# A change to a kernel

A Trainium2 kernel in raw Bass. Each change is traced through the code before it is run; then its result is given, and at the end why.

## The inputs

From the reference program:

~~~python
kernel_name = 'mk_hybrid_d1_jaxref_r4_6a0e86'
~~~

The reference program's inputs, by name, type and shape:

~~~text
L0_attn_a_x: float32 [4, 1024, 256]
L0_attn_a_w_qkv: float32 [768, 256]
L0_attn_a_w_gated: float32 [256, 256]
L0_attn_a_w_proj: float32 [256, 256]
L0_attn_a_gn_weight: float32 [256]
L0_attn_a_gn_bias: float32 [256]
L0_attn_b_time_maa_x: float32 [256]
L0_attn_b_time_maa_wkvrg: float32 [5, 256]
L0_attn_b_tm_w1: float32 [256, 160]
L0_attn_b_tm_w2: float32 [5, 32, 256]
L0_attn_b_time_decay: float32 [256]
L0_attn_b_td_w1: float32 [256, 64]
L0_attn_b_td_w2: float32 [64, 256]
L0_attn_b_time_faaaa: float32 [16, 16]
L0_attn_b_Wr: float32 [256, 256]
L0_attn_b_Wk: float32 [256, 256]
L0_attn_b_Wv: float32 [256, 256]
L0_attn_b_Wg: float32 [256, 256]
L0_attn_b_Wo: float32 [256, 256]
L0_attn_b_ln_w: float32 [256]
L0_attn_b_ln_b: float32 [256]
L0_ffn_Wg: float32 [8, 256]
L0_ffn_bg: float32 [8]
L0_ffn_w1: float32 [8, 512, 256]
L0_ffn_w2: float32 [8, 256, 256]
~~~

## The kernel

This version passes the check below. Parts that the changes do not touch are left out, as marked.

~~~python
from contextlib import ExitStack
import concourse.bass as bass
from concourse import mybir
ALU = mybir.AluOpType
ACT = mybir.ActivationFunctionType
F32 = mybir.dt.float32
BF16 = mybir.dt.bfloat16
AX = mybir.AxisListType.X
P = 128
C = 256
KT = C // P
B, T = 4, 1024
# ... lines 13 to 17 left out
BANK = 512
# ... lines 19 to 21 left out
def moments(dve, stats, scratch, mean, vare, step, first, n):
    even, odd = stats[:, :, 0:3], stats[:, :, 3:6]
    total, apart, squares = scratch[:, 0, :], scratch[:, 1, :], scratch[:, 2, :]
    dve.tensor_tensor(total, even[:, :, 1], odd[:, :, 1], ALU.add).then_inc(step, 1)
    dve.tensor_tensor(apart, even[:, :, 1], odd[:, :, 1], ALU.subtract).then_inc(step, 1)
    dve.tensor_tensor(squares, even[:, :, 2], odd[:, :, 2], ALU.add).then_inc(step, 1)
# ... lines 28 to 36 left out
def retention(nc, held, semaphores, d, x, x_loaded, x_stats, w_split, home):
    with ExitStack() as ctx:
# ... lines 39 to 184 left out
        with nc.Block() as block:
# ... lines 186 to 276 left out
            def _(act):
# ... lines 278 to 316 left out
                def normed(b, n):
# ... lines 318 to 320 left out
                    for k in range(KT):
                        act.activation(ynorm[:, k, n * HALF:(n + 1) * HALF], yt[:, b % 2, k, n * HALF:(n + 1) * HALF],
                                       ACT.Identity, bias=gn_shift[:, k:k + 1], scale=gn_scale[:, k:k + 1]) \
# ... lines 324 to 347 left out
            def _(pe):
# ... lines 349 to 386 left out
                def gate(i):
                    pe.wait_ge(v_ready, (i + 1) * 3)
                    for m in range(KT):
                        for k in range(KT):
                            mm = pe.matmul(ps_g[:, m * P:(m + 1) * P], w_gate[:, k, m * P:(m + 1) * P], xnt[:, i % 2, k, :],
                                           start=(k == 0), stop=(k == KT - 1))
                    mm.then_inc(gate_in_psum, 1)
# ... lines 394 to 464 left out
                for i in range(TILES):
# ... lines 466 to 482 left out
                    gate(i)
# ... lines 484 to 705 left out
def experts(nc, held, semaphores, used, d, x, ln_stats, w_split, name, xn_rows, y_rows, xs_loaded, ys_stored, home, weight, rec_loaded, first_rows, out=None):
    with ExitStack() as ctx:
# ... lines 708 to 861 left out
        with nc.Block() as block:
# ... lines 863 to 1119 left out
            def _(dve):
# ... lines 1121 to 1277 left out
                def gate(n, u):
                    dve.wait_ge(silu_ready, n + 1)
                    dve.tensor_tensor(act_in[:, u % 2, :], silu_g[:, u % 2, :], ps_h[:, u % 2, FF:2 * FF], ALU.mult) \
                        .then_inc(act_ready, 1)
# ... lines 1282 to 1292 left out
                def turn_of_loop(turn):
                    for n in range(turn * UNROLL, min((turn + 1) * UNROLL, NTILES)):
                        gate(n, n % UNROLL)
# ... lines 1296 to 1339 left out
TC = 512
CT = TC // P
CPB = T // TC
CHUNKS = B * CPB
def recurrence(nc, held, semaphores, used, d, x, x_stats, y_rows, home, weight, rec_loaded, first_rows, name="rec"):
    with ExitStack() as ctx:
# ... lines 1346 to 1364 left out
        ident, mean_m, same_head, earlier = const("ident"), const("head_mean"), const("same_head"), const("earlier")
# ... lines 1366 to 1372 left out
        eps = sb("eps", [P, 1])
# ... lines 1374 to 1411 left out
        square = sb("square", [P, KT, TC])
        hidden = square[:, 0, :]
        hidden_g = square[0:2 * LORA, 1, :]
        silu_g = sb("silu_g", [P, KT, TC])
        k_rows = silu_g[:].rearrange("p k t -> p (k t)").rearrange("p (i c) -> p i c", i=CT)
        core = ps("core", [P, 4, BANK])
        Y0, U0 = 2 * KT * SUB, 2 * KT * SUB + 2 * SUB
        even = ps("even", [P, KT, BANK])
        odd = ps("odd", [P, KT, BANK])
        even_columns = even[:].rearrange("p k t -> p (k t)")
# ... lines 1422 to 1441 left out
        mix_scaled = sem("mix_scaled")
# ... lines 1443 to 1479 left out
        var_in_psum = sem("var_in_psum")
        log_ready = sem("log_ready")
# ... lines 1482 to 1489 left out
        W_1, W_0, V_0, V_1, K_0, R_0, K_1, R_1, G_0, G_1 = range(1, 11)
        MIXES = 10
# ... lines 1492 to 1510 left out
        with nc.Block() as block:
            @block.sync
            def _(sp):
                for s in used:
                    sp.sem_clear(s)
                for c in range(1, CHUNKS):
# ... lines 1517 to 1521 left out
                sp.wait_ge(ys_loaded, (CHUNKS - 1) * 32)
# ... lines 1523 to 1526 left out
            def _(pool):
# ... lines 1528 to 1542 left out
                def add_token(c, position, tile, kt):
                    pool.wait_ge(mix_scaled, c * MIXES + position)
# ... lines 1545 to 1572 left out
                for n in range(-2, CHUNKS + 1):
                    now, ahead, behind = 0 <= n < CHUNKS, 0 <= n + 1 < CHUNKS, n >= 1
                    if behind:
                        sum_y(n - 1)
                    if now:
                        carry(n)
                    if ahead:
                        add_token(n + 1, W_1, mixed["w"], 1)
                        add_token(n + 1, W_0, mixed["w"], 0)
                        add_token(n + 1, V_0, mixed["v"], 0)
                        add_token(n + 1, V_1, mixed["v"], 1)
                    if now:
                        add_near_1(n)
                    if ahead:
                        add_token(n + 1, K_0, mixed["k"], 0)
                        add_token(n + 1, R_0, mixed["r"], 0)
                    if now:
                        add_near_23(n)
                    if ahead:
                        add_token(n + 1, K_1, mixed["k"], 1)
                        add_token(n + 1, R_1, mixed["r"], 1)
                        add_token(n + 1, G_0, mixed_g[(n + 1) % 2], 0)
                        add_token(n + 1, G_1, mixed_g[(n + 1) % 2], 1)
                    if n == -2:
                        rstd_of_first(0)
                        rstd_of_first(1)
                        pool.memset(eps[:], EPS).then_inc(zeroed, 1)
# ... lines 1600 to 1602 left out
                    elif n + 2 < CHUNKS:
                        rstd_of(n + 2)
            @block.scalar
            def _(act):
                def norm(c):
                    if c >= 1:
                        act.wait_ge(ln_rstd, 2 * c)
                    for i in range(CT):
                        if c == 0:
                            act.wait_ge(first_rstd, 2 * (2 * i // CT + 1))
                        act.activation(xn[:, i, :], x[:, c * CT + i, :], ACT.Identity, bias=offset[:, i:i + 1],
                                       scale=rstd[:, i:i + 1]).then_inc(xn_ready, 1)
                def tokens(c):
                    last = no_token[:] if c % CPB == 0 else xnt[:, :, TC:TC + 1]
                    if c > 0:
                        act.wait_ge(mix_ready, c * MIXES)
# ... lines 1619 to 1624 left out
                    act.activation(xnt[:, :, 1:TC + 1].rearrange("p k (i t) -> p i k t", i=2),
                                   even[:].rearrange("p i (k t) -> p i k t", k=KT), ACT.Copy).then_inc(xnt_ready, 1)
                def hidden_out(c):
                    act.wait_ge(hidden_in_psum, c + 1)
                    if c >= 2:
                        act.wait_ge(normed, (c - 1) * KT)
                    act.activation(hidden, odd[:, 0, :], ACT.Tanh).then_inc(hidden_ready, 1)
                    act.activation(hidden_g, odd[0:2 * LORA, 1, :], ACT.Tanh).then_inc(hidden_ready, 1)
                def hidden_d_out(c):
                    act.wait_ge(d_in_psum, c + 1)
                    act.activation(hidden_d[:], odd[:, 0, :], ACT.Tanh).then_inc(hidden_d_ready, 1)
                def decay_of(c):
                    act.wait_ge(decay_in_psum, c + 1)
                    if c > 0:
                        act.wait_ge(chain, (c - 1) * CHAIN + R2)
                    for kt in range(KT):
                        act.activation(w[1][:, kt, :], even[:, kt, :], ACT.Exp, bias=decay[:, kt:kt + 1]) \
                            .then_inc(decay_out, 1)
                    act.wait_ge(decay_out, (c + 1) * KT)
                    act.activation(w[1][:], w[1][:], ACT.Exp, scale=-1.0).then_inc(decay_ready, 1)
                def k_out(c):
                    act.wait_ge(k_in_psum, (c + 1) * KT)
                    act.activation(k[:], even[:], ACT.Copy).then_inc(k_ready, 1)
                def r_out(c):
                    act.wait_ge(r_in_psum, c + 1)
                    act.activation(r[:], even[:], ACT.Copy).then_inc(r_ready, 1)
                def v_out(c):
                    act.wait_ge(v_in_psum, c + 1)
                    act.activation(v[:].rearrange("p i c -> p (i c)"), odd_columns, ACT.Copy).then_inc(v_ready, 1)
                def v_heads_out(c):
                    act.wait_ge(v_ready, c * 2 + 1)
                    act.activation(own_columns(v_flat, 0, CT * NH),
                                   v[:].rearrange("p i (n two e) -> p (i n) two e", two=2, e=HD), ACT.Copy).then_inc(v_ready, 1)
                def vt_out(c):
                    act.wait_ge(vt_in_psum, c + 1)
                    act.activation(vt[:].rearrange("p k (h t) -> p (k h) t", h=2), core[:, :, 0:Y0], ACT.Copy).then_inc(vt_ready, 1)
                def silu(c, kt):
                    act.wait_ge(g_in_psum, c * KT + kt + 1)
                    act.wait_ge(u_in_psum, c + 1)
                    act.activation(silu_g[:, kt, :], odd[:, kt, :], ACT.Silu).then_inc(silu_ready, 1)
                def square_out(c):
                    act.wait_ge(y_summed, (c + 1) * KT)
                    if c >= 1:
                        act.wait_ge(normed, c * KT)
                    if c + 1 < CHUNKS:
# ... lines 1670 to 1679 stand in the diff
                def k8_rest(c):
                    act.wait_ge(chain, c * CHAIN + K4)
                    copy(c, blocks(k_8, 4)[:, :, 1, :], blocks(k, 4)[:, :, 1, :])
                def k12_rest(c):
                    copy(c, blocks(k_12, 8)[:, :, 1, 0:4], blocks(k, 8)[:, :, 1, 0:4])
                def k16_rest(c):
                    act.wait_ge(chain, c * CHAIN + K8)
                    act.wait_ge(k_copied, c * COPIES + K8_REST)
                    copy(c, blocks(k_16, 8)[:, :, 1, :], blocks(k_8, 8)[:, :, 1, :])
                sixteens_of_64 = k_16[:].rearrange("p k (b s i) -> p (k b) s i", s=4, i=16)
                def k32_rest(c):
                    act.wait_ge(chain, c * CHAIN + K16)
                    act.wait_ge(k_copied, c * COPIES + K16_REST)
                    copy(c, k_32[:].rearrange("p k b i -> p (k b) i")[:, :, 16:32], sixteens_of_64[:, :, 1, :])
                def k64_rest(c):
                    copy(c, k_64[:].rearrange("p k (b s i) -> p (k b) s i", s=4, i=16)[:, :, 3, :], sixteens_of_64[:, :, 3, :])
                def parted(into, source):
                    for e in range(HEADS):
                        act.activation(into(e), source, ACT.Copy, scale=one_of[:, e:e + 1]).then_inc(r_parted, 1)
                def r4_parted(c):
                    act.wait_ge(chain, c * CHAIN + R4)
                    parted(lambda e: r_4p[:, :, e, :, :], r[:].rearrange("p k (b i) -> p k b i", i=16)[:, :, :, 4:16])
                def r16_parted(c):
                    act.wait_ge(chain, c * CHAIN + R16)
                    parted(lambda e: r_16p[:, :, e, :, :], r[:].rearrange("p k (b two i) -> p k b two i", two=2, i=16)[:, :, :, 1, :])
                def r32_parted(c):
                    act.wait_ge(chain, c * CHAIN + R32)
                    parted(lambda e: r_32p[:, :, e, :, :], r[:].rearrange("p k (b two i) -> p k b two i", two=2, i=32)[:, :, :, 1, :])
                def mult_out(c):
                    act.wait_ge(chain, c * CHAIN + W64)
                    if c == 0:
                        act.wait_ge(zeroed, N_ZEROED)
                    else:
                        act.wait_ge(state_ready, c)
                    act.activation(s_mult[:, :, :, 1:SPC + 1], w[64][:].unsqueeze(2).to_broadcast([P, KT, PAIR, SPC]), ACT.Copy) \
                        .then_inc(s_mult_ready, 1)
                def k_rows_out(c):
                    act.wait_ge(k_rows_in_psum, c + 1)
                    if c >= 1:
                        act.wait_ge(gated, c * KT)
                    act.activation(k_rows.rearrange("p i c -> p (i c)"), even_columns, ACT.Copy).then_inc(k_rows_ready, 1)
                def y_raw(c, i):
                    act.wait_ge(y_in_psum, c * CT + i + 1)
                    if i < 2:
                        act.wait_ge(probs_ready, c * CT + i + 3)
                    if i == 0 and c > 0:
                        act.wait_ge(out_in_psum, c)
                    own = slice(Y0 + i % 2 * SUB, Y0 + i % 2 * SUB + SUB)
                    act.activation(y[:, :, i * P:(i + 1) * P].rearrange("p k (h t) -> p h k t", h=2),
# ... lines 1729 to 1738 stand in the diff
                        y_raw(n - 1, 3)
                    if now:
                        r_out(n)
                    if behind:
                        square_out(n - 1)
                        silu(n - 1, 0)
                        silu(n - 1, 1)
                        act.preload_act_table_set("natural_log_exp_and_others")
                    if ahead:
                        tokens(n + 1)
                    if now:
                        v_out(n)
                        k8_rest(n)
                    if behind:
                        if n == 1:
                            act.wait_ge(zeroed, N_ZEROED)
                        log(n - 1)
                    if now:
                        vt_out(n)
                    if behind:
                        root(n - 1)
                    if now:
                        r4_parted(n)
                    if ahead:
                        if n == -1:
                            act.wait_ge(rec_loaded, 32)
                        act.preload_act_table_set("exp_and_others")
                    if now:
                        k12_rest(n)
                    if ahead:
                        hidden_out(n + 1)
                    if now:
                        k16_rest(n)
                        r16_parted(n)
                        k32_rest(n)
                        r32_parted(n)
                        k64_rest(n)
                        k_rows_out(n)
                        v_heads_out(n)
                    if now:
                        mult_out(n)
                    if ahead:
                        hidden_d_out(n + 1)
                    if now:
                        y_raw(n, 0)
                    if ahead:
                        decay_of(n + 1)
                    if now:
# ... lines 1787 to 1789 left out
            def _(pe):
                def rows_of(g):
                    return slice(g * PAIR, (g + 1) * PAIR)
                def transpose_x(c):
# ... lines 1794 to 1796 left out
                    for i in range(CT):
                        if c == 0:
                            pe.wait_ge(xn_ready, i + 1)
                        for kt in range(KT):
                            mm = pe.transpose(even[:, i // 2, kt * C + i % 2 * P:kt * C + i % 2 * P + P],
                                              xn[:, i, kt * P:(kt + 1) * P], ident[:])
                    mm.then_inc(xt_in_psum, 1)
                def linear(bank, weights, source, columns):
                    for kt in range(KT):
                        mm = pe.matmul(bank, weights[:, kt, columns], source[:, kt, :], start=(kt == 0), stop=(kt == KT - 1))
                    return mm
                def hiddens(c):
                    if c == 0:
                        pe.wait_ge(xnt_ready, 1)
                        keep_going(odd[:, 1, :], 14)
                    pe.wait_ge(mixed_x_ready, (c + 1) * KT)
                    if c >= 1:
                        pe.wait_ge(v_ready, (c - 1) * 2 + 1)
                    linear(odd[:, 0, :], tm_w1, mixed["w"], slice(0, P))
                    linear(odd[0:2 * LORA, 1, :], tm_w1, mixed["w"], slice(P, P + 2 * LORA)).then_inc(hidden_in_psum, 1)
                def deltas(into, first, kt):
                    for f in (first, first + 1):
                        mm = pe.matmul(into[:, f - first, :], tm_w2[LORA * f:LORA * (f + 1), kt * P:(kt + 1) * P],
                                       hidden[LORA * f:LORA * (f + 1), :], start=True, stop=True)
                    mm.then_inc(delta_in_psum, 1)
                def deltas_wv_1(c):
                    if c >= 1:
                        pe.wait_ge(near_v, c * 4)
                    pe.wait_ge(hidden_ready, c * 2 + 2)
                    deltas(odd, 0, 1)
                def deltas_wv_0(c):
                    if c >= 2:
                        pe.wait_ge(x_added, c - 1)
                    elif c == 1:
                        pe.wait_ge(near_v, 2)
                    else:
                        pe.wait_ge(xnt_ready, 1)
                    deltas(even, 0, 0)
                def deltas_kr_0(c):
                    pe.wait_ge(mix_scaled, c * MIXES + V_1)
                    deltas(odd, 2, 0)
                def deltas_kr_1(c):
                    if c >= 1:
                        pe.wait_ge(k_rows_ready, c)
                    else:
                        pe.wait_ge(mix_scaled, V_0)
# ... lines 1843 to 1860 stand in the diff
                def keys(c, m):
                    if m == 0:
                        pe.wait_ge(mix_ready, c * MIXES + K_1)
                        pe.wait_ge(decay_out, (c + 1) * KT)
                    linear(even[:, m, :], w_of["k"], mixed["k"], slice(m * P, (m + 1) * P)).then_inc(k_in_psum, 1)
                def receptances(c):
                    pe.wait_ge(mix_ready, c * MIXES + R_1)
                    pe.wait_ge(k_ready, c + 1)
                    for m in range(KT):
                        mm = linear(even[:, m, :], w_of["r"], mixed["r"], slice(m * P, (m + 1) * P))
                    mm.then_inc(r_in_psum, 1)
                def values(c):
                    pe.wait_ge(mix_ready, c * MIXES + V_1)
                    if c == 0:
                        pe.wait_ge(w_v_centred, 1)
                        pe.wait_ge(mix_scaled, G_1)
                    else:
                        pe.wait_ge(silu_ready, c * KT)
                    for i in range(CT):
                        for kt in range(KT):
                            mm = pe.matmul(odd[:, i // 2, i % 2 * C:(i % 2 + 1) * C], mixed["v"][:, kt, i * P:(i + 1) * P],
                                           w_of["v"][:, kt, :], start=(kt == 0), stop=(kt == KT - 1))
                    mm.then_inc(v_in_psum, 1)
                def transpose_v(c):
                    pe.wait_ge(v_ready, c * 2 + 1)
                    if c == 0:
                        pe.wait_ge(core_zeroed, 1)
                    else:
                        pe.wait_ge(y_out, c * CT)
                    for i in range(CT):
                        for kt in range(KT):
                            mm = pe.transpose(core[:, 2 * kt + i // 2, i % 2 * P:i % 2 * P + P], v[:, i, kt * P:(kt + 1) * P],
                                              ident[:])
                    mm.then_inc(vt_in_psum, 1)
                def gate(c, kt):
                    pe.wait_ge(mix_ready, c * MIXES + G_1)
                    if c + 1 < CHUNKS:
                        pe.wait_ge(mix_scaled, (c + 1) * MIXES + G_1)
                    else:
                        pe.wait_ge(near_v, c * 4 + 4)
# ... lines 1901 to 1911 stand in the diff
                    for kt in range(KT):
                        mm = pe.matmul(into[:, kt, 0:3 * FOURS], same_head[:], source[:, kt, :, :], start=True, stop=True)
                    mm.then_inc(near_in_psum, 1)
                def near_1_sum(c):
                    pe.wait_ge(chain, c * CHAIN + NEAR_1)
                    pe.wait_ge(near_v, c * 4 + 1)
                    near(c, even, near_1)
                def near_23_sum(c):
                    pe.wait_ge(chain, c * CHAIN + NEAR_3)
                    if c + 1 < CHUNKS:
                        pe.wait_ge(hidden_ready, (c + 2) * 2)
                    else:
                        pe.wait_ge(v_ready, c * 2 + 1)
                    near(c, odd, near_23)
                def scores_of(g, kt):
                    return core[:, KT * g + kt, 0:Y0].rearrange("p (e t) -> p e t", e=HEADS)
                def channels_of(g):
                    return slice(g * OWN, (g + 1) * OWN)
                def scores_by_4(c, i):
                    if i == 0:
                        pe.wait_ge(vt_ready, c + 1)
                    else:
                        pe.wait_ge(probs_ready, c * CT + i)
                    if i == 2:
                        pe.wait_ge(u_masked, (c + 1) * 2)
                    if i == 3:
                        pe.wait_ge(y_out, c * CT + 1)
                    pe.wait_ge(chain, c * CHAIN + K12)
                    pe.wait_ge(k_copied, c * COPIES + K12_REST)
                    pe.wait_ge(r_parted, c * PARTS + HEADS)
                    for kt in range(KT):
                        for n, keys_to in ((1, k), (2, k_8), (3, k_12)):
                            for h in range(2):
                                first = i * P + h * SUB
                                for g in range(P // OWN):
                                    into = scores_of(g, kt)[h * SUB:(h + 1) * SUB].rearrange("p e (b q j) -> p e b q j", q=4, j=4)
                                    pe.matmul(into[:, :, :, n, :], keys_to[channels_of(g), kt, first:first + SUB],
                                              r_4p[channels_of(g), kt, :, first // 16:first // 16 + 4, (n - 1) * 4:n * 4],
                                              start=True, stop=True)
                def scores_by_16(c, i):
                    pe.wait_ge(k_copied, c * COPIES + K16_REST)
                    pe.wait_ge(r_parted, c * PARTS + 2 * HEADS)
                    for kt in range(KT):
                        for h in range(2):
                            for half in range(2):
                                first = i * P + h * SUB + half * 32
                                rows = slice(h * SUB + half * 32, h * SUB + half * 32 + 16)
                                for g in range(P // OWN):
                                    pe.matmul(scores_of(g, kt)[rows, :, half * 32 + 16:half * 32 + 32],
                                              k_16[channels_of(g), kt, first:first + 16], r_16p[channels_of(g), kt, :, first // 32, :],
                                              start=True, stop=True)
                def scores_by_32(c, i):
                    pe.wait_ge(k_copied, c * COPIES + K32_REST)
                    pe.wait_ge(chain, c * CHAIN + K32)
                    pe.wait_ge(r_parted, c * PARTS + PARTS)
                    for kt in range(KT):
                        for h in range(2):
                            for g in range(P // OWN):
                                mm = pe.matmul(scores_of(g, kt)[h * SUB:h * SUB + 32, :, 32:64], k_32[channels_of(g), kt, 2 * i + h, :],
                                               r_32p[channels_of(g), kt, :, 2 * i + h, :], start=True, stop=True)
                    mm.then_inc(score_in_psum, 1)
# ... lines 1973 to 1983 stand in the diff
                    mm.then_inc(k_rows_in_psum, 1)
                def additions(c):
                    pe.wait_ge(k_rows_ready, c + 1)
                    pe.wait_ge(score_in_psum, c * CT + 2)
                    for i in range(CT):
                        for kt in range(KT):
                            for h in range(2):
                                rows = slice(h * SUB, (h + 1) * SUB)
                                for g in range(GROUPS):
                                    own = slice(kt * P + g * PAIR, kt * P + (g + 1) * PAIR)
                                    mm = pe.matmul(core[rows_of(g), KT * h + kt, U0 + i * PAIR:U0 + (i + 1) * PAIR],
                                                   k_rows[rows, i, own], v[rows, i, own], start=True, stop=True)
                    mm.then_inc(u_in_psum, 1)
                def outputs(c, i):
                    pe.wait_ge(state_ready, c + 1)
                    pe.wait_ge(chain, c * CHAIN + R64)
                    pe.wait_ge(v_ready, (c + 1) * 2)
                    if i < 2:
                        pe.wait_ge(score_in_psum, c * CT + i + 3)
                    else:
                        pe.wait_ge(probs_ready, c * CT + CT)
                        pe.wait_ge(y_out, c * CT + i)
                    own_y = slice(Y0 + i % 2 * SUB, Y0 + i % 2 * SUB + SUB)
                    for e in range(2):
                        for kt in range(KT):
                            for h in range(2):
                                rows = slice(h * SUB, (h + 1) * SUB)
                                for g in range(GROUPS):
                                    pe.matmul(core[rows_of(g), KT * h + kt, own_y],
                                              v_heads[rows, i, kt * HPT + 2 * g + e, :],
                                              probs[rows, i % 2, KT * (g // 2) + kt, g % 2 * 2 + e, :],
                                              start=(e == 0), stop=False)
                    for h in range(2):
                        for kt in range(KT):
                            for g in range(GROUPS):
                                mm = pe.matmul(core[rows_of(g), KT * h + kt, own_y], state[rows_of(g), kt, :, 2 * i + h],
                                               r[rows_of(g), kt, i * P + h * SUB:i * P + (h + 1) * SUB], start=False, stop=True)
                    mm.then_inc(y_in_psum, 1)
                def variance(c):
                    pe.wait_ge(square_ready, c + 1)
                    if c + 2 < CHUNKS:
                        pe.wait_ge(xnt_ready, c + 3)
                    elif c + 1 < CHUNKS:
                        pe.wait_ge(r_ready, CHUNKS)
# ... lines 2028 to 2035 stand in the diff
                        pe.wait_ge(y_rstd_ready, CHUNKS)
                        keep_going(odd[:, 0, :], 13)
                    pe.wait_ge(gated, (c + 1) * KT)
# ... lines 2039 to 2045 stand in the diff
                                           w_of["o"][:, kt, :], start=(kt == 0), stop=(kt == KT - 1))
                        if c + 1 == CHUNKS and i == CT // 2 - 1:
                            mm.then_inc(half_in_psum, 1)
                    mm.then_inc(out_in_psum, 1)
                def keep_going(into, times):
                    for _ in range(times):
                        pe.transpose(into[:, 0:P], ident[:], ident[:])
                pe.wait_ge(rec_loaded, 32)
                for n in range(-2, CHUNKS + 1):
                    now, ahead, behind = 0 <= n < CHUNKS, 0 <= n + 1 < CHUNKS, n >= 1
                    if now:
                        values(n)
                    if behind:
                        variance(n - 1)
                    if now:
                        transpose_v(n)
                        near_0(n)
                    if ahead:
                        hiddens(n + 1)
                    if now:
                        near_1_sum(n)
                        scores_by_4(n, 0)
                        near_23_sum(n)
                    if behind:
                        output(n - 1)
                    if now:
                        scores_by_16(n, 0)
                        scores_by_32(n, 0)
                    if ahead:
                        deltas_wv_1(n + 1)
                        deltas_wv_0(n + 1)
                    if now:
                        scores_by_4(n, 1)
                        scores_by_16(n, 1)
                        transpose_k(n)
                        scores_by_32(n, 1)
                    if ahead:
                        deltas_kr_0(n + 1)
                    if now:
                        additions(n)
                    if ahead:
                        hidden_decay(n + 1)
                    if now:
                        scores_by_4(n, 2)
                        scores_by_16(n, 2)
                        scores_by_32(n, 2)
                    if ahead:
                        deltas_kr_1(n + 1)
                    if now:
                        outputs(n, 0)
                    if ahead:
                        deltas_g(n + 1)
                        decays(n + 1)
                    if now:
# ... lines 2100 to 2118 stand in the diff
            @block.vector
            def _(dve):
                def step(op):
                    op.then_inc(chain, 1)
                def after(c, position):
                    dve.wait_ge(chain, c * CHAIN + position)
                def decay_product(c, n):
                    if n == 1:
                        dve.wait_ge(decay_ready, c + 1)
                    else:
                        after(c, {2: W2, 4: W4, 8: W8, 16: W16, 32: W32}[n])
                    if n == 32 and c >= 1:
                        dve.wait_ge(s_mult_ready, c)
                    pairs = products(n)
                    step(dve.tensor_tensor(w[2 * n][:].rearrange("p k b -> p (k b)"), pairs[:, :, 0], pairs[:, :, 1], ALU.mult))
                def near_products(c):
                    dve.wait_ge(r_ready, c + 1)
                    dve.wait_ge(k_ready, c + 1)
                    if c >= 1:
                        dve.wait_ge(y_summed, c * KT)
                        dve.wait_ge(near_added, c * 3)
                    for kt in range(KT):
                        step(dve.scalar_tensor_tensor(y_near[:, kt, :], r[:, kt, :], bonus[:, kt:kt + 1], k[:, kt, :],
                                                      ALU.mult, ALU.mult))
                    step(dve.tensor_tensor(near_1[:].rearrange("p k b i -> p (k b) i"), fours(r)[:, :, 1:4], fours(k)[:, :, 0:3],
                                           ALU.mult))
                def to_twos(c):
                    after(c, NEAR_1)
                    step(dve.tensor_tensor(blocks(k, 1)[:, :, 0, :], blocks(k, 1)[:, :, 0, :], of_blocks(products(1)[:, :, 1], 1),
                                           ALU.mult))
                    step(dve.tensor_tensor(blocks(r, 1)[:, :, 1, :], blocks(r, 1)[:, :, 1, :], of_blocks(products(1)[:, :, 0], 1),
                                           ALU.mult))
                    pairs = near_23[:].rearrange("p k b i -> p (k b) i")
                    after(c, K2)
                    step(dve.tensor_tensor(pairs[:, :, 0:1], fours(r)[:, :, 2:3], fours(k)[:, :, 0:1], ALU.mult))
                    after(c, R2)
                    step(dve.tensor_tensor(pairs[:, :, 1:3], fours(r)[:, :, 3:4].to_broadcast([P, KT * FOURS, 2]),
                                           fours(k)[:, :, 0:2], ALU.mult))
                def raise_r(c, n):
                    own = blocks(r, n)[:, :, 1, :]
                    step(dve.tensor_tensor(own, own, of_blocks(products(n)[:, :, 0], n), ALU.mult))
# ... lines 2160 to 2205 left out
                def times_v_0(c):
                    dve.wait_ge(vt_ready, c + 1)
                    dve.wait_ge(near_in_psum, c * 3 + 1)
                    dve.tensor_tensor(y_near[:], even[:], vt[:], ALU.mult).then_inc(near_v, 1)
                def times_v_1(c):
                    dve.wait_ge(near_in_psum, c * 3 + 2)
                    dve.tensor_tensor(near_1[:], even[:, :, 0:3 * FOURS].rearrange("p k (b i) -> p k b i", i=3),
# ... lines 2213 to 2221 left out
                def token_shift(c):
                    dve.wait_ge(xnt_ready, c + 1)
                    if c >= 1:
                        dve.wait_ge(mix_scaled, c * MIXES)
# ... lines 2226 to 2233 left out
                def mix(c, f, kt, bank):
                    i = maa_of[f]
                    tile = mixed_g[c % 2] if f == "g" else mixed[f]
                    dve.scalar_tensor_tensor(tile[:, kt, :], bank, maa[:, i, kt:kt + 1], sx[:, kt, :], ALU.add, ALU.mult) \
                        .then_inc(mix_scaled, 1)
                def mix_wv(c):
# ... lines 2240 to 2244 left out
                    mix(c, "w", 0, even[:, 0, :])
                    mix(c, "v", 0, even[:, 1, :])
                    mix(c, "v", 1, odd[:, 1, :])
                def mix_kr(c, kt):
# ... lines 2249 to 2251 left out
                    bank = (odd, even)[kt]
# ... lines 2253 to 2284 left out
                def norm_y(c):
                    dve.wait_ge(y_summed, (c + 1) * KT)
                    dve.wait_ge(y_rstd_ready, c + 1)
                    for kt in range(KT):
                        dve.scalar_tensor_tensor(y[:, kt, :], y[:, kt, :], ln_w[:, kt:kt + 1], square[:, kt, :], ALU.mult, ALU.mult) \
# ... lines 2290 to 2296 left out
                def last_out(c, h):
# ... lines 2298 to 2303 left out
                    dve.tensor_tensor(half, half, even[:, h, :], ALU.add).then_inc(x_added, 1)
# ... lines 2305 to 2315 left out
                def add_ys(c, part):
                    if part == 0:
                        dve.wait_ge(ys_loaded, c * 32)
                    tile = (xn, second_y)[part // 2]
                    for i in range(part % 2 * CT // 2, (part % 2 + 1) * CT // 2):
                        own = x[:, c * CT + i, :]
                        share = weight[:, part // 2, c * CT + i:c * CT + i + 1]
                        if part >= 2:
                            dve.wait_ge(ys_added, c * 2 * CT + i + 1)
                        dve.scalar_tensor_tensor(own, tile[:, i, :], share, own, ALU.mult, ALU.add).then_inc(ys_added, 1)
# ... lines 2326 to 2367 left out
                for n in range(-1, CHUNKS + 1):
                    now, ahead, behind = 0 <= n < CHUNKS, 0 <= n + 1 < CHUNKS, n >= 1
                    then = n + 2 < CHUNKS
                    if now:
# ... lines 2372 to 2375 left out
                    if ahead:
                        token_shift(n + 1)
                    if now:
                        to_fours(n)
                        if then:
                            add_ys(n + 2, 0)
                        k_to_eights(n)
                    if ahead:
                        mix_x(n + 1)
                    if n == -1:
                        add_ys(n + 2, 0)
                    if now:
                        k_to_twelves(n)
                        k_to_sixteens(n)
                        times_v_0(n)
                    if behind:
                        norm_y(n - 1)
                    if now:
                        r_to_eights(n)
                    if behind:
                        gate_y(n - 1)
                    if now:
                        r_to_sixteens(n)
                    if then:
                        add_ys(n + 2, 1)
                    if now:
                        times_v_1(n)
                        decay_product(n, 8)
                        decay_product(n, 16)
                        k_to_32(n)
                        r_to_32(n)
                        times_v_23(n)
                        k_to_64(n)
                    if n == CHUNKS:
                        last_out(n - 1, 0)
                        last_out(n - 1, 1)
                    elif behind:
                        add_out(n - 1)
                    if now:
                        mask(n, 0)
                    if ahead:
                        mix_wv(n + 1)
# ... lines 2418 to 2430 stand in the diff
                        mask(n, 2)
                    if ahead:
                        mix_g(n + 1)
                    if then:
                        add_ys(n + 2, 3)
                        stats_of_x(n + 2, 0)
                    if now:
                        mask(n, 3)
                    if then:
                        stats_of_x(n + 2, 1)
                    if ahead:
                        decay_product(n + 1, 1)
                    if then:
                        moments_of_x(n + 2)
                    if behind and n < CHUNKS:
                        stats_of_out(n - 1)
                dve.wait_ge(x_stats_ready, TILES)
def _shape_constants():
    import numpy as np
    f = np.float32
    half = np.arange(0, HD, 2, dtype=f)
    inv_freq = (f(1.0) / f(10000.0) ** (half / f(HD))).astype(f)
    t = np.arange(T, dtype=f)
    freqs = np.repeat((t[:, None] * inv_freq[None, :]).astype(f), 2, axis=1)
    scale_vec = (half + f(0.4 * HD)) / f(1.4 * HD)
    power = (t - T // 2) / f(512.0)
    scale = np.repeat(scale_vec[None, :].astype(np.float64) ** power[:, None], 2, axis=1)
    cos, sin = np.cos(freqs).astype(np.float64), np.sin(freqs).astype(np.float64)
    sin[:, 0::2] *= -1.0
    gamma = (f(1.0) - f(2.0) ** (f(-5.0) - np.arange(NH, dtype=f))).astype(np.float64)
    decay = gamma[None, :, None] ** np.arange(T, dtype=np.float64)[:, None, None]
    both = []
    for wave in (cos, sin):
        q = decay * (wave * scale)[:, None, :] * HD ** -0.5
        k = (wave / scale)[:, None, :] / decay
        table = np.concatenate([q.reshape(T, C), k.reshape(T, C)], axis=1)
        both.append(np.ascontiguousarray(table.reshape(TPB, P, 2 * C).transpose(1, 0, 2)).astype(f))
    i = np.arange(P)
    head = i // HD
    same = (head[:, None] == head[None, :]).astype(f)
    out = {
# ... lines 2472 to 2573 left out
~~~

## The check

Each version is built for the chip and then run in the instruction-level simulator with its race detector on. The run must end, and the outputs must be finite and agree with the reference within bounds. A version can fail by a data race, a semaphore race, a deadlock, NaN or inf, wrong values, a read of memory that it has not written, or a refusal by the build. The simulator fills memory that was never written with NaN and refuses most reads of bytes that still belong to an earlier tile.

## Change 1, to the kernel above

~~~diff
--- before.py
+++ after.py
@@ -1670,10 +1670,11 @@
                         act.wait_ge(delta_in_psum, (c + 2) * 5)
                     act.activation(square[:], y[:], ACT.Square).then_inc(square_ready, 1)
                 def log(c):
-                    act.wait_ge(var_in_psum, c + 1)
-                    act.activation(square[:], even[:], ACT.Ln, bias=eps[:]).then_inc(log_ready, 1)
+                    for kt in range(KT):
+                        act.wait_ge(var_in_psum, c * KT + kt + 1)
+                        act.activation(square[:, kt, :], even[:, kt, :], ACT.Ln, bias=eps[:]).then_inc(log_ready, 1)
                 def root(c):
-                    act.wait_ge(log_ready, c + 1)
+                    act.wait_ge(log_ready, (c + 1) * KT)
                     act.activation(square[:], square[:], ACT.Exp, scale=-0.5).then_inc(y_rstd_ready, 1)
                 def copy(c, into, source):
                     act.activation(into, source, ACT.Copy).then_inc(k_copied, 1)
@@ -1729,10 +1730,10 @@
                                    core[:, :, own].rearrange("p (h k) t -> p h k t", k=KT), ACT.Copy).then_inc(y_out, 1)
                 for n in range(-2, CHUNKS + 1):
                     now, ahead, behind = 0 <= n < CHUNKS, 0 <= n + 1 < CHUNKS, n >= 1
+                    if now:
+                        k_out(n)
                     if behind:
                         y_raw(n - 1, 2)
-                    if now:
-                        k_out(n)
                     if ahead:
                         norm(n + 1)
                     if behind:
@@ -1843,18 +1844,19 @@
                     deltas(even, 2, 1)
                 def deltas_g(c):
                     pe.wait_ge(hidden_d_ready, c + 1)
+                    pe.wait_ge(mix_scaled, c * MIXES + R_0)
                     for kt in range(KT):
                         mm = pe.matmul(odd[:, kt, :], tm_w2_g[LORA * kt:LORA * (kt + 1), kt * P:(kt + 1) * P],
                                        hidden_g[LORA * kt:LORA * (kt + 1), :], start=True, stop=True)
                     mm.then_inc(delta_in_psum, 1)
                 def hidden_decay(c):
                     pe.wait_ge(mix_ready, c * MIXES + W_0)
-                    pe.wait_ge(mix_scaled, c * MIXES + R_0)
+                    pe.wait_ge(mix_scaled, c * MIXES + K_0)
                     linear(odd[:, 0, :], td_w1, mixed["w"], slice(0, P)).then_inc(d_in_psum, 1)
                 def decays(c):
                     pe.wait_ge(hidden_d_ready, c + 1)
-                    pe.wait_ge(mix_scaled, c * MIXES + R_1)
                     for kt in range(KT):
+                        pe.wait_ge(mix_scaled, c * MIXES + (K_1, R_1)[kt])
                         own = slice(kt * LORA_D, (kt + 1) * LORA_D)
                         mm = pe.matmul(even[:, kt, :], td_w2[own, kt * P:(kt + 1) * P], hidden_d[own, :], start=True, stop=True)
                     mm.then_inc(decay_in_psum, 1)
@@ -1901,11 +1903,11 @@
                     linear(odd[:, kt, :], w_of["g"], mixed_g[c % 2], slice(kt * P, (kt + 1) * P)).then_inc(g_in_psum, 1)
                 def near_0(c):
                     pe.wait_ge(chain, c * CHAIN + NEAR_0B)
-                    if c >= 1:
-                        pe.wait_ge(log_ready, c)
-                    else:
+                    if c == 0:
                         pe.wait_ge(xnt_ready, min(2, CHUNKS))
                     for kt in range(KT):
+                        if c >= 1:
+                            pe.wait_ge(log_ready, (c - 1) * KT + kt + 1)
                         mm = pe.matmul(even[:, kt, :], same_head[:], y_near[:, kt, :], start=True, stop=True)
                     mm.then_inc(near_in_psum, 1)
                 def near(c, into, source):
@@ -1973,11 +1975,11 @@
                 def transpose_k(c):
                     pe.wait_ge(chain, c * CHAIN + K64B)
                     pe.wait_ge(k_copied, c * COPIES + K64_REST)
-                    if c + 1 < CHUNKS:
-                        pe.wait_ge(mix_scaled, (c + 1) * MIXES + V_0)
-                    else:
+                    if c + 1 == CHUNKS:
                         pe.wait_ge(x_added, c)
                     for i in range(CT):
+                        if c + 1 < CHUNKS and i % 2 == 0:
+                            pe.wait_ge(mix_scaled, (c + 1) * MIXES + (W_0, V_0)[i // 2])
                         for kt in range(KT):
                             mm = pe.transpose(even[:, i // 2, i % 2 * C + kt * P:i % 2 * C + (kt + 1) * P],
                                               k_64[:, kt, i * P:(i + 1) * P], ident[:])
@@ -2028,8 +2030,7 @@
                     else:
                         pe.wait_ge(k_rows_ready, CHUNKS)
                     for kt in range(KT):
-                        mm = pe.matmul(even[:, kt, :], mean_m[:], square[:, kt, :], start=True, stop=True)
-                    mm.then_inc(var_in_psum, 1)
+                        pe.matmul(even[:, kt, :], mean_m[:], square[:, kt, :], start=True, stop=True).then_inc(var_in_psum, 1)
                 def output(c):
                     if c + 1 == CHUNKS:
                         pe.wait_ge(silu_ready, CHUNKS * KT)
@@ -2039,7 +2040,7 @@
                     if c + 1 < CHUNKS:
                         pe.wait_ge(near_v, (c + 1) * 4 + 2)
                     else:
-                        pe.wait_ge(log_ready, c + 1)
+                        pe.wait_ge(log_ready, (c + 1) * KT)
                     for i in range(CT):
                         for kt in range(KT):
                             mm = pe.matmul(even[:, i // 2, i % 2 * C:(i % 2 + 1) * C], y[:, kt, i * P:(i + 1) * P],
@@ -2100,19 +2101,19 @@
                         scores_by_4(n, 3)
                         scores_by_16(n, 3)
                         scores_by_32(n, 3)
+                    if ahead:
+                        keys(n + 1, 0)
+                    if now:
                         outputs(n, 1)
                     if ahead:
-                        keys(n + 1, 0)
+                        keys(n + 1, 1)
                     if now:
                         outputs(n, 2)
-                    if ahead:
-                        keys(n + 1, 1)
-                    if now:
+                        gate(n, 0)
                         outputs(n, 3)
                     if ahead:
                         receptances(n + 1)
                     if now:
-                        gate(n, 0)
                         gate(n, 1)
                     if n + 2 < CHUNKS:
                         transpose_x(n + 2)
@@ -2418,13 +2419,13 @@
                     if now:
                         decay_product(n, 32)
                         r_to_64(n)
+                    if then:
+                        add_ys(n + 2, 2)
                     if ahead:
                         mix_kr(n + 1, 0)
                     if now:
                         mask(n, 1)
                         states(n)
-                    if then:
-                        add_ys(n + 2, 2)
                     if ahead:
                         mix_kr(n + 1, 1)
                     if now:
~~~

### Trace

1. Hunks in order.
- `log`: two activations, one per `kt`, on `even[:, kt]` and `square[:, kt]`, counting `var_in_psum` and `log_ready` by KT. `root` waits for `(c + 1) * KT`.
- ACT loop: `k_out(n)` moves ahead of `y_raw(n - 1, 2)`.
- `deltas_g` gains a wait on `R_0`. `hidden_decay` waits for `K_0`. `decays` waits for K_1, then R_1.
- `near_0`: `log_ready` wait per `kt`.
- `transpose_k`: W_0 before i=0, V_0 before i=2.
- `variance`: an increment per matmul. `output`: last-chunk wait rescaled.
- PE loop: `keys` earlier, and `gate(n, 0)` ahead of `outputs(n, 3)`.
- DVE loop: `add_ys(n + 2, 2)` ahead of `mix_kr(n + 1, 0)`.

2. Counts of `var_in_psum` and `log_ready`. Per chunk, PE posts 2 and ACT posts 2. Chunk 0: log waits 1, 2; root waits 2. Chunk 3: log waits 7, 8; root waits 8. Chunk 7: 15, 16; root 16. `near_0(c)` waits `(c - 1) * KT + kt + 1`: c=1 gives 1, 2; c=7 gives 13, 14. The last `output` waits 16. All printed users are rescaled. Each semaphore's printed increments come from one engine. An unseen user in the omitted lines cannot be judged.

3. Does log kt=0 overwrite `square` while the second variance matmul still reads it? That matmul reads `square[:, 1, :]`, and log kt=0 writes `square[:, 0, :]`, so the bytes are disjoint. Log kt=1 waits for the second increment. In PSUM, `even` is [P, 2, 512] fp32, so each kt is one 2 KiB bank. PE writes bank 1 while ACT reads bank 0, and the Trainium skill's PSUM page counts only the same bank and quadrant as a collision.

4. `near_0(n)` kt=0 writes bank 0 after log kt=0 has read it, and kt=1 waits for log kt=1. `near_in_psum` is raised on the last matmul, so `times_v_0` sees both. PE issues variance(n-1) before near_0(n), and ACT's log needs nothing from near_0. There is no cycle here.

5. `hidden_decay(c)` writes `odd[:, 0, :]`. Its previous contents are `deltas(odd, 2, 0)`: f=2 (k) in bank 0, f=3 (r) in bank 1. Position K_0=5 precedes R_0=6, so the k mix has read bank 0 at count 5. The bank 1 reader R_0 may still run beside it, in another bank. ACT's `hidden_d_out` also reads only bank 0.

6. `deltas_g(c)` writes both odd banks. Bank 0's reader is tanh, closed by `hidden_d_ready`; bank 1's reader is R_0, closed by the new `pe.wait_ge(mix_scaled, c * MIXES + R_0)`. This is the wait that moved out of `hidden_decay`. The body of `mix_kr` is partly left out, but `bank = (odd, even)[kt]` and the positions agree with it.

7. `decays(c)`: bank 0 of even held k's delta, read at K_1=7; bank 1 held r's, read at R_1=8. The loop waits for `(K_1, R_1)[kt]` in that order. `decay_of` waits for `decay_in_psum`, raised after both. Can R_1 fail to arrive? DVE reaches `mix_kr(n + 1, 1)` after `states(n)`, whose PE producer `additions(n)` is earlier, and `deltas_kr_1` is earlier too. It arrives.

8. `transpose_k(c)`: i=0, 1 write even bank 0, i=2, 3 bank 1. `mix_wv` reads `even[:, 0, :]` for W_0=2, then `even[:, 1, :]` for V_0=3. Chunk 0 waits 12 then 13; chunk 6 waits 72 and 73; chunk 7 takes `x_added` 7 before the loop. Every bank is covered.

9. PE reorder, middle trip n=3: scores(3,3), keys(4,0), outputs(3,1), keys(4,1), outputs(3,2), gate(3,0), outputs(3,3), receptances(4), gate(3,1). `keys(4, 0)` waits `decay_out` 10 from ACT `decay_of(4)`, which follows `y_raw(3, 0)`. That needs outputs(3,0) and probs_ready 15, from mask(3,2), whose scores(3,2) are already issued. `decays(4)` is also issued before. `mix_ready` 47 needs Pool's K_1 after `add_near_23(3)`, whose sums come earlier. No wait points forward.

10. Banks for keys: both even banks were last read by the two Exps, and `decay_out` 10 covers both, so keys(4,1) is covered as well. Receptances still wait `k_ready` 5.

11. ACT reorder: `k_out(4)` waits `k_in_psum` 10, raised before outputs(3,2) on PE. Then y_raw(3,2) waits outputs(3,2), which waits `y_out` 14, i.e. y_raw(3,1). Its call must lie in the left-out end of the ACT trip, since the passing version needs it; were it after k_out, keys would still be ahead. outputs(3,3) waits y_out 15 from y_raw(3,2), whose ACT predecessor k_out needs only keys. There is no circle. n=0: keys(0, ·) stand in PE trip -1, so k_out(0) is served.

12. Does the earlier `k_out(4)` overwrite k of chunk 3 too soon? PE reads it in scores_by_4(3,3), ahead of keys on PE, and matmuls complete in order. DVE's reads lie behind chain NEAR_3, K12 and K64B, which PE waited for before keys. ACT's copies are earlier, and their completion counts are waited for by PE. `r` stays protected, because receptances remain after outputs(3,3).

13. `gate(n, 0)` earlier writes odd bank 0. `mix_scaled` (n+1)*10+10 says mix_g(n+1) has read the deltas. DVE reaches mix_g before mask(n,3), which outputs(n,2) already needed, so no new stall arises. For n=7, `near_v` 32 covers near_23's reader. `silu` still waits `g_in_psum`, in the order kt=0 then 1. Mixed_g reads are covered by `mix_ready` G_1 of n.

14. Core banks: outputs(n,1) still comes after y_raw(n,0), by scores_by_4(3)'s `y_out` wait. Keys or gates touch no core bank. The overlap of outputs(n,1) with mask(n,3) in one bank at disjoint columns has the same waits as before: `score_in_psum` only. The skill's page warns of this on silicon; the change does not create it, since outputs(n,1) still follows scores(n,3) with the same wait, now with keys between them, which only delays it.

15. `add_ys(n + 2, 2)`: waits `ys_added` c*8+i+1. For c=1 that is 9, 10, raised by part 0 of the same chunk. Part 1 precedes too. `second_y` is covered by `ys_loaded` in part 0. Part 3 and stats come after. At n=-1 it runs between mix_wv(0) and mix_kr(0,0), with the same producers.

16. Weighing: no fault is found. The riskiest new access is `deltas_g`/`hidden_decay` into odd while the r mix may still read bank 1, closed by the added R_0 wait; next is `k_out` overwriting `k`, closed by `k_in_psum` after the scores on PE. What remains is unseen users of the rescaled semaphores. The forecast is a pass.

Verdict before the run: it passes the check (chance of passing: 88 in 100).

### Result

The version passed the check. It also gave the right result on a Trainium2 chip.

## Why change 1 passed

A near version failed with a data race:

~~~text
PsumBankConflict: PSUM bank conflict (core 0): PE WRITE(rec_odd) and the earlier DVE READ(rec_odd) both use PSUM bank 7, partitions 0-31, and nothing orders them: the earlier instruction is DVE instruction #910 and engine PE is only synchronized with DVE instructions through #909.
[cut]
~~~

From that version to this one:

~~~diff
--- before.py
+++ after.py
@@ -1845,4 +1845,5 @@
                 def deltas_g(c):
                     pe.wait_ge(hidden_d_ready, c + 1)
+                    pe.wait_ge(mix_scaled, c * MIXES + R_0)
                     for kt in range(KT):
                         mm = pe.matmul(odd[:, kt, :], tm_w2_g[LORA * kt:LORA * (kt + 1), kt * P:(kt + 1) * P],
~~~

The weak place is chunk 0's prologue on `odd`. `hidden_decay` now waits only for `K_0`. That suffices for its own write to `odd[:, 0, :]`, since the k mix has then read that bank. The r mix of `mix_kr(0, 0)` may still be reading `odd[:, 1, :]`. `deltas_g` writes both banks, and `hidden_d_ready` carries order only through the K_0 mix. The added `pe.wait_ge(mix_scaled, c * MIXES + R_0)` closes this.

The near version lacks only that line. Its message has a PE write and a DVE read of `rec_odd` in bank 7, with PE synchronized through DVE #909 but not #910. Likely #909 is the K_0 mix and #910 the R_0 mix; the message does not name the functions. Likely the trip is n = -1. In trips with `now`, `scores_by_4(n, 2)` waits for `probs_ready` c*4+2, apparently raised by `mask(n, 1)`, which DVE issues after `mix_kr(n + 1, 0)`; the mask body is not printed. At n = -1 no such wait exists. Before the change, the R_0 wait in `hidden_decay` protected the later `deltas_g`.

The bank rule comes from the message and agrees with the PSUM page of the Trainium skill: two engines may not use one bank and quadrant together.

The trace in hindsight. The forecast was right. Step 6 decided it: it found bank 1's reader, the added wait that closes it, and that this wait had moved out of `hidden_decay`. It did not say that chunk 0 is the exposed trip. No step that the verdict rests on proves false. Steps 9, 11 and 14 lean on left-out lines. Step 11 places `y_raw(3, 1)` by inference. Step 14 supposes an "overlap of outputs(n,1) with mask(n,3) in one bank", but `mask` and its waits are not printed, so the overlap was a guess. It is most likely false: the checker reports an unordered PE write and DVE read of one bank and quadrant, as the near version's message shows, and it passed this version. The pass settles that the rescaled semaphores have no stale user whose effect the checker detects, and that the new PE and ACT orders do not deadlock. The chip run gave the right result but does not prove every timing safe.

To carry over. When a wait before a one-bank PSUM write is loosened, follow the later writes on that engine that had relied on it, and check the prologue trip, where other work's waits are absent, for a bank whose reader is no longer covered.
